# A change to a kernel

A Trainium2 kernel in raw Bass. Each change is traced through the code before it is run; then its result is given, and at the end why.

## The inputs

The reference program's inputs, by name, type and shape:

~~~text
L0_attn_x: float32 [2, 1024, 128]
L0_attn_Wg_w: float32 [128, 128]
L0_attn_Wg_b: float32 [128]
L0_attn_Wr_w: float32 [128, 128]
L0_attn_Wr_b: float32 [128]
L0_attn_Wk_w: float32 [128, 128]
L0_attn_Wk_b: float32 [128]
L0_attn_Wv_w: float32 [128, 128]
L0_attn_Wv_b: float32 [128]
L0_attn_Wo_w: float32 [128, 128]
L0_attn_Wo_b: float32 [128]
L0_attn_mg: float32 [128]
L0_attn_mr: float32 [128]
L0_attn_mk: float32 [128]
L0_attn_mv: float32 [128]
L0_attn_w: float32 [16, 8]
L0_attn_u: float32 [16, 8]
L0_ffn_Wqkv: float32 [6, 128, 3072]
L0_ffn_q_scale: float32 [6, 64]
L0_ffn_k_scale: float32 [6, 64]
L0_ffn_Wo: float32 [6, 1024, 128]
L0_ffn_ln_g: float32 [6, 128]
L0_ffn_ln_b: float32 [6, 128]
L0_ffn_W1: float32 [6, 128, 682]
L0_ffn_b1: float32 [6, 682]
L0_ffn_W2: float32 [6, 341, 128]
L0_ffn_b2: float32 [6, 128]
L0_c: float32 [2, 128]
L0_wmod: float32 [128, 768]
L1_attn_w_qkv: float32 [3072, 128]
L1_attn_w_out: float32 [128, 1024]
L1_attn_rel_bias: float32 [255, 16]
L1_ffn_gate_w: float32 [128, 8]
L1_ffn_w1: float32 [8, 128, 512]
L1_ffn_b1: float32 [8, 512]
L1_ffn_w2: float32 [8, 512, 128]
L1_ffn_b2: float32 [8, 128]
L1_c: float32 [2, 128]
L1_wmod: float32 [128, 768]
~~~

## The kernel

This version passes the check below. Parts that the changes do not touch are left out, as marked.

~~~python
from contextlib import ExitStack
import concourse.bass as bass
import concourse.mybir as mybir
F32 = mybir.dt.float32
BF16 = mybir.dt.bfloat16
F32R = mybir.dt.float32r
U32 = mybir.dt.uint32
ALU = mybir.AluOpType
ACT = mybir.ActivationFunctionType
AX = mybir.AxisListType
P = 128
B = 2
N = 1024
TOK = B * N
CH = 512
NCH = TOK // CH
PAD = 33
LAYERS = 6
HEADS = 16
HD = 64
PAIRS = HEADS // 2
WIN = 32
BLK = 128
WPB = BLK // WIN
SLOTS = TOK // BLK
INNER = HEADS * HD
FF = 341
FB = 3
# ... lines 29 to 34 left out
def build(nc, A, out):
    with ExitStack() as whole:
# ... lines 37 to 40 left out
        bank = whole.enter_context(nc.psum_tensor("bank", [P, 8, CH], F32))
        x_main = sb("x_main", [P, B, N])
        h_in = sb("h_in", [P, B, PAD + N])
        h_mid = sb("h_mid", [P, B, PAD + N])
        ident = sb("ident", [P, P])
        mean_w = sb("mean_w", [P, P])
        eps = sb("eps", [P, 1])
        mod = sb("mod", [P, 2, 6, B])
# ... lines 49 to 60 left out
                S = type("S", (), first_sems)
# ... lines 62 to 112 left out
def time_mixing_and_local(nc, A, sb, sem, bank, ident, mean_w, eps, x_main, h_in, h_mid, mod, gate_a):
    ALL = LAYERS * SLOTS
    PAIR = 2 * BLK
    CHUNKS = ALL // 2
    BLOCKS = SLOTS // 2
    WCH = 6
    WS = 10
    with ExitStack() as ctx:
# ... lines 121 to 132 left out
        mask = buf("mask", [P, 2, PAIRS * HD], BF16)
        ident_b = buf("ident_b", [P, P], BF16)
        center_w = buf("center_w", [P, P])
# ... lines 136 to 138 left out
        qk = buf("qk", [P, 2, 2 * INNER])
        ssq = buf("ssq", [P, 2, 2 * HEADS])
        rn = buf("rn", [P, 2, 2 * HEADS])
        least = buf("least", [P, 2])
# ... lines 143 to 145 left out
        k_t = buf("k_t", [P, 2, PAIRS, WIN + BLK])
# ... lines 147 to 156 left out
        f_gate = buf("f_gate", [P, FB, PAIR])
        f_rstd, f_hid = f_squares, f_gate
        mask_f = f_squares[:, 0:2 * HD].rearrange("p (a k) -> p a k", a=2)
# ... lines 160 to 169 left out
        S = type("S", (), sems)
# ... lines 171 to 176 left out
        STEPS = range(-4, ALL + 5)
# ... lines 178 to 182 left out
        T = type("T", (), t_sems)
        numbers = [s.num for s in (*sems.values(), *t_sems.values())]
        vec = buf("vec", [P, 14])
# ... lines 186 to 189 left out
        neg_b = vec[:, 13:14]
        def rows(t, n):
            return t.rearrange("p (a k) -> p a k", a=n)
        wmod = rows(v_tok[:, :, :, :].rearrange("p a b n -> p (a b n)")[:, 0:2 * 6 * P], 2)
        tm_w = rows(w_1[:, 1, 0:5 * P], 5)
        group_mean_w, g_center, g_mix = (w_2[:, 1, i, :] for i in range(3))
        stat = rows(prob[:, :, :, :, :].rearrange("p a h b k -> p (a h b k)"), NCH)
        mixed = v[:, :, :, :, :].rearrange("p r w h d -> p (r w h d)").rearrange("p (r i n) -> p r i n", r=2, i=4)
# ... lines 198 to 205 stand in the diff
        def live(g):
            return 0 <= g < ALL
        def even(i, back):
            c = (i - back) // 2
            return c if (i - back) % 2 == 0 and 0 <= c < CHUNKS else None
        def tokens(t, g):
            lo = PAD + g % SLOTS // 2 * BLK
# ... lines 213 to 290 left out
        with nc.Block(no_gpsimd_drain=True) as blk:
            @blk.sync
            def _(sp):
# ... lines 294 to 304 left out
                def load_scale(layer, i):
# ... lines 306 to 309 left out
                    if i == 0:
                        sp.dma_start(qk_scale[:, r, 0, :], src.to_broadcast([P, 2 * HD])).then_inc(s_scale[r], 16)
                    else:
                        a, h = (i - 1) // 2, (i - 1) % 2
                        to, at = HD * a + 32 * h, HD * a + 32 - 32 * h
                        sp.dma_start(qk_scale[:, r, 1, to:to + 32], src[:, at:at + 32].to_broadcast([P, 32]))\
                          .then_inc(s_scale[r], 16)
                def load_x(c):
                    if c >= BLOCKS:
                        sp.wait_ge(S.ff_out, c - BLOCKS + 1)
                    if c >= 2:
                        sp.wait_ge(S.staged, c - 1)
                    for f, back in halves:
# ... lines 323 to 328 stand in the diff
                        for par in range(2):
                            lo = HD * par
                            sp.dma_start(v[lo:lo + WIN, g % 2, 0, :, :], v[lo + WIN:lo + 2 * WIN, g % 2, WPB - 1, :, :])\
                              .then_inc(S.look, 16)
                    for par in range(2):
                        lo = HD * par
                        src = v_tok[:, g % 2, par, :].rearrange("p (h d) -> p h d", d=HD)
                        sp.dma_start(v[lo + WIN:lo + 2 * WIN, g % 2, 0, :, :], src[0:WIN]).then_inc(s_v[g % 2], 16)
# ... lines 337 to 364 left out
                sp.dma_start(group_mean_w, A["group_mean"]).then_inc(T.w, 16)
                load_w(0)
                load_w(1)
                sp.dma_start(mask_f, A["mask"]).then_inc(S.mask, 16)
# ... lines 369 to 373 left out
                    load_layer(0, n)
                for k in range(2, WCH):
                    load_w(k)
# ... lines 377 to 389 stand in the diff
                    if live(i + 1):
                        load_v(i + 1)
                    if even(i, 3) is not None:
                        load_f_x(even(i, 3))
# ... lines 394 to 416 left out
            def _(pool):
                def split_low(k):
                    pool.wait_ge(S.w_high, k + 1)
                    pool.tensor_tensor(w_low[:, k % WS, :], w_raw[:, k % 2, :], w_high[:, k % WS, :].bitcast(F32),
                                       ALU.subtract).then_inc(S.w_low, 1)
# ... lines 422 to 438 left out
                def rotate(g, a):
# ... lines 440 to 453 left out
                    pool.tensor_tensor(qr[:, g % 2, half], qr[:, g % 2, half], t_sin[:, :], ALU.add).then_inc(S.rotated, 1)
                def clear_look(g):
                    pool.wait_ge(S.scores, g - 1)
                    pool.memset(k_t[:, g % 2, :, 0:WIN], 0.0).then_inc(S.k_cleared, 1)
                def add_bias(n):
                    if n == 0:
                        pool.wait_ge(T.mod, 3)
                    pool.wait_ge(T.a_mean, n + 1)
                    pool.tensor_scalar(piece(x_main, n), piece(x_main, n), bias_gated[:, n % 2:n % 2 + 1], None, ALU.add)\
# ... lines 463 to 473 stand in the diff
                    add_bias(n)
# ... lines 475 to 496 stand in the diff
                        split_low(k)
                    if live(i + 1):
                        rotate(i + 1, 0)
                    c = even(i, -3)
# ... lines 501 to 514 left out
            def _(pe):
# ... lines 516 to 524 left out
                def project_qk(g, j):
                    if j == 0:
                        pe.wait_ge(S.staged, g // 2 + 1)
                    project(g, ("qk", g, j), WCH * (g // SLOTS) + j).then_inc(S.proj, 1)
                def project_v(g, par):
                    project(g, ("v", g, par), WCH * (g // SLOTS) + 4 + par).then_inc(S.v_proj, 1)
                def turn_qk(g, j):
                    if j % 2 == 0:
                        pe.wait_ge(S.rotated, 2 * g + j // 2 + 1)
                    wait_free(pe, "turn", g, j)
                    for n in range(4):
                        mm = pe.transpose(bank[:, turn_bank("turn", g, j), n * P:(n + 1) * P],
                                          qr[:, g % 2, (4 * j + n) * P:(4 * j + n + 1) * P], ident[:, :])
                    mm.then_inc(S.turned, 1)
# ... lines 539 to 546 stand in the diff
                        pe.wait_ge(S.av_out, 2 * (g - 2) + 1)
                    for par in range(2):
                        pe.matmul(bank[:, score_bank(g, par), :], ident_b[:, :], mask[:, 1 if has_look(g) else 0, :],
                                  start=True, stop=False, skip_group_check=True)
                    for hp in range(PAIRS):
# ... lines 552 to 630 left out
                def modulation(la):
                    pe.wait_ge(T.wmod, 16)
                    pe.wait_ge(T.silu, 1)
                    for j in range(6):
                        mm = pe.matmul(bank[:, 6 + la, j * B:(j + 1) * B], wmod[:, la, j * P:(j + 1) * P], c_silu[:, la, :],
                                       start=True, stop=True)
                    mm.then_inc(T.mod_mm, 1)
                def first_mean(n):
# ... lines 639 to 642 left out
                    pe.matmul(bank[:, n, :], center_w[:, :], piece(x_main, n), start=True, stop=True).then_inc(T.a_mean, 1)
                def first_var(n):
                    pe.wait_ge(T.a_squared, n + 1)
# ... lines 646 to 725 stand in the diff
                        if live(i + 2):
                            project_qk(i + 2, j)
                    if even(i, 5) is not None:
                        variance(even(i, 5))
                    if live(i - 2):
# ... lines 731 to 753 left out
            def _(act):
                def split_high(k):
                    act.wait_ge(s_w[k % 2], 16 * (k // 2 + 1))
                    wait_place(act, k)
                    act.copy(w_high[:, k % WS, :], w_raw[:, k % 2, :]).then_inc(S.w_high, 1)
                def empty_qk(g, j):
# ... lines 760 to 763 left out
                    act.copy(qk[:, g % 2, j * CH:(j + 1) * CH], bank[:, turn_bank("qk", g, j), :]).then_inc(S.proj_out, 1)
                def square_qk(g):
                    act.wait_ge(S.proj_out, 4 * (g + 1))
                    if g >= 2:
                        act.wait_ge(S.turned, 4 * (g - 1))
                    act.activation(qr[:, g % 2, :], qk[:, g % 2, :], ACT.Square).then_inc(S.squared, 1)
# ... lines 770 to 776 stand in the diff
                    act.wait_ge(S.clamped, g + 1)
                    act.activation(rn[:, g % 2, :], rn[:, g % 2, :], ACT.Ln, bias=least[:, 1:2]).then_inc(S.ln, 1)
                    act.wait_ge(S.ln, g + 1)
                    act.activation(rn[:, g % 2, :], rn[:, g % 2, :], ACT.Exp, scale=-0.5).then_inc(S.inv_norm, 1)
                def empty_v(g, par):
# ... lines 782 to 784 left out
                    act.copy(v_tok[:, g % 2, par, :], bank[:, turn_bank("v", g, par), :]).then_inc(S.v_out, 1)
# ... lines 786 to 828 left out
                def gate(c):
                    layer = c // BLOCKS
                    for j in range(FB):
# ... lines 832 to 835 left out
                        act.activation(f_gate[0:m, j, :], bank[0:m, turn_bank("up", c, j), 0:PAIR], ACT.Gelu,
                                       bias=lvec[0:m, layer % 2, 6 + j:7 + j]).then_inc(S.gated, 1)
                    act.preload_act_table_set("natural_log_exp_and_others")
                def first_square(n):
                    act.wait_ge(T.a_mean, n + 1)
                    act.activation(stat[:, n, :], bank[:, n, :], ACT.Square).then_inc(T.a_squared, 1)
                def first_rstd(n):
                    act.wait_ge(T.a_var, n + 1)
# ... lines 844 to 887 stand in the diff
                act.preload_act_table_set("natural_log_exp_and_others")
                act.wait_ge(T.consts, 4)
# ... lines 890 to 892 left out
                    first_rstd(n)
                act.wait_ge(T.w, 48)
# ... lines 895 to 929 stand in the diff
                            empty_turned(i, j)
                        if live(i + 2):
                            empty_qk(i + 2, j)
                    if live(i - 2):
                        empty_att(i - 2, 0)
                        empty_att(i - 2, 1)
                    if even(i, 5) is not None:
                        inverse_dev(even(i, 5))
                    for k in splits_at(i):
                        if k % WCH < 4:
                            split_high(k)
                    if live(i + 1):
                        empty_v(i + 1, 0)
                    if live(i - 1):
                        empty_prob(i - 1, 0)
                        empty_prob(i - 1, 1)
                    if even(i, 5) is not None:
# ... lines 947 to 952 stand in the diff
                        exponent(i)
                    if even(i, 5) is not None:
# ... lines 955 to 960 stand in the diff
                        if k % WCH >= 4:
                            split_high(k)
            @blk.vector
            def _(dve):
# ... lines 965 to 1028 left out
                def hidden(c, j):
                    n, m = FB * c + j, FROWS[j]
                    dve.wait_ge(S.gated, n + 1)
                    dve.scalar_tensor_tensor(out=f_hid[0:m, j, :], in0=bank[0:m, turn_bank("up", c, j), PAIR:2 * PAIR],
                                             scalar=lvec[0:m, c // BLOCKS % 2, 3 + j:4 + j], in1=f_gate[0:m, j, :],
                                             op0=ALU.add, op1=ALU.mult).then_inc(S.hidden, 1)
                def finish(c):
                    dve.wait_ge(S.down, c + 1)
                    if c % BLOCKS < BLOCKS - 1:
                        dve.wait_ge(s_x[(c + 1) % 2], 32 * ((c + 1) // 2 + 1))
                    dve.scalar_tensor_tensor(out=block(h_in, c),
# ... lines 1040 to 1049 stand in the diff
                    dve.wait_ge(T.gate_steps, 3 * la + 1)
                    dve.tensor_scalar(a, a, -1.0, None, ALU.add).then_inc(T.gate_steps, 1)
                    dve.wait_ge(T.gate_steps, 3 * la + 2)
                    dve.tensor_tensor(g, g, a, ALU.mult).then_inc(T.gate_steps, 1)
                    dve.wait_ge(T.gate_steps, 3 * la + 3)
                    dve.scalar_tensor_tensor(out=g, in0=g, scalar=0.25, in1=a, op0=ALU.max, op1=ALU.mult).then_inc(T.mod, 1)
                def first_scale(n):
                    if n == 0:
                        dve.wait_ge(T.mod, 1)
# ... lines 1059 to 1064 stand in the diff
                        dve.wait_ge(T.proj_g, n - 1)
                        dve.wait_ge(T.mix, 3 * (n - 1))
                    dve.tensor_tensor(diff[:, n % 2, :], piece(h_mid, n, PAD), piece(h_mid, n, PAD, 1), ALU.subtract)\
                       .then_inc(T.diff, 1)
                    dve.wait_ge(T.diff, n + 1)
                def mix(n, i, used):
                    if n >= 2:
                        dve.wait_ge(used, n - 1)
                    share = 5 + (2, 3, 1)[i]
                    dve.scalar_tensor_tensor(out=mixed[:, n % 2, i, :], in0=diff[:, n % 2, :], scalar=vec[:, share:share + 1],
                                             in1=piece(h_mid, n, PAD, 1), op0=ALU.mult, op1=ALU.add).then_inc(T.mix, 1)
                def keys_values(n):
                    if n >= 2:
# ... lines 1078 to 1084 stand in the diff
                        dve.wait_ge(T.decay, 2)
                    else:
                        dve.wait_ge(T.scan, n)
                    dve.wait_ge(T.kv, n + 1)
                    dve.tensor_tensor_scan(acc[:, n, :], decay[:, 1:2].to_broadcast([P, CH]), kv[:, n % 2, :],
                                           0.0 if n < 2 else acc[:, n - 2, CH - 1:CH], ALU.mult, ALU.add).then_inc(T.scan, 1)
                def receive(n):
                    dve.wait_ge(T.scan, n + 1)
                    dve.scalar_tensor_tensor(out=kv[:, n % 2, :], in0=kv[:, n % 2, :], scalar=vec[:, 10:11], in1=acc[:, n, :],
# ... lines 1094 to 1160 stand in the diff
                        shift_scores(i, 0)
                    if even(i, 5) is not None:
                        norm(even(i, 5))
                    if even(i, 6) is not None:
                        finish(even(i, 6))
                    if live(i):
# ... lines 1167 to 1172 stand in the diff
                        for j in range(FB):
                            hidden(even(i, 5), j)
                    if live(i - 2):
                        add_residual(i - 2)
                    if live(i - 1):
# ... lines 1178 to 1180 left out
def full_attention(nc, A, sb, sem, bank, ident, h_in, padded, x_chunk, mod):
    QB = N // P
    PER = B * QB
    UNITS = PAIRS * PER
    HALVES = PAIRS * B
    UPQ = 4
# ... lines 1187 to 1192 left out
    with ExitStack() as ctx:
# ... lines 1194 to 1222 left out
        S = type("S", (), sems)
# ... lines 1224 to 1277 left out
        STEPS = range(UNITS + 2 * UPQ)
        with nc.Block(no_gpsimd_drain=True) as block:
# ... lines 1280 to 1327 left out
            def _(pool):
# ... lines 1329 to 1354 left out
                def add(n):
# ... lines 1356 to 1379 left out
            def _(pe):
# ... lines 1381 to 1426 left out
                def weigh_v(q, s):
# ... lines 1428 to 1432 left out
                    for kb in range(KB // UPQ * s, KB // UPQ * (s + 1)):
                        for a in range(4):
                            rows = slice(32 * a, 32 * a + 32)
# ... lines 1436 to 1442 left out
                def spread_inverse(q):
# ... lines 1444 to 1446 left out
                    for a in range(4):
                        rows = slice(32 * a, 32 * a + 32)
# ... lines 1449 to 1484 left out
            def _(act):
# ... lines 1486 to 1510 left out
                def exponent(u):
# ... lines 1512 to 1518 left out
                    act.activation(prob[:, u % 2, 0, :], bank[:, 0:2, :].rearrange("p a n -> p (a n)"), ACT.Exp,
                                   bias=neg_max[:, u % 2, 0:1], accum_out=sums[:, 0:1]).then_inc(S.probs, 1)
# ... lines 1521 to 1523 left out
                    for part in range(2):
                        act.activation(prob[:, u % 2, 1, CH * part:CH * part + CH], bank[:, 2 + part, :], ACT.Exp,
                                       bias=neg_max[:, u % 2, 1:2], accum_out=sums[:, 1 + part:2 + part]).then_inc(S.probs, 1)
# ... lines 1527 to 1629 left out
def experts(nc, A, sb, sem, bank, ident, h_in, x_main, mod, out):
    CHUNKS = EXPERTS * NCH
    with ExitStack() as ctx:
# ... lines 1633 to 1666 left out
        S = type("S", (), {n: sem(f"s_ex_{n}") for n in names})
# ... lines 1668 to 1676 left out
        with nc.Block(no_gpsimd_drain=True) as block:
            @block.sync
            def _(sp):
# ... lines 1680 to 1705 left out
                rows = out.rearrange("b (t p) d -> p (b t) d", p=P)
# ... lines 1707 to 1717 left out
                def split_low(e):
                    r = e % 2
                    pool.wait_ge(S.w_high, 2 * e + 1)
                    pool.tensor_tensor(w1_low[:, r, :], w1[:, r, :], w1_high[:, r, :].bitcast(F32), ALU.subtract)\
                        .then_inc(S.w_low, 1)
                    pool.wait_ge(S.w_high, 2 * e + 2)
                    pool.tensor_tensor(w2_low[:, r, :, :], w2[:, r, :, :], w2_high[:, r, :, :].bitcast(F32), ALU.subtract)\
                        .then_inc(S.w_low, 1)
# ... lines 1726 to 1794 left out
                def split_high(e):
                    r = e % 2
                    act.wait_ge(s_w1[r], 16 * (e // 2 + 1))
                    if e >= 2:
                        act.wait_ge(S.up, EFB * NCH * (e - 1))
                    act.copy(w1_high[:, r, :], w1[:, r, :]).then_inc(S.w_high, 1)
                    act.wait_ge(s_w2[r], 16 * (e // 2 + 1))
                    if e >= 2:
                        act.wait_ge(S.down, NCH * (e - 1))
                    act.copy(w2_high[:, r, :, :], w2[:, r, :, :]).then_inc(S.w_high, 1)
# ... lines 1805 to 1927 left out
    scale = np.power(base[None, :], power[:, None]).astype(f)
    qk = np.stack([scale * f(8.0), f(1.0) / scale], 1)
# ... lines 1930 to 1936 left out
    key = np.arange(HD)
# ... lines 1938 to 1940 left out
    mask = np.where(np.stack([start, allowed], 1), f(0), f(-1e30)).astype(f)
# ... lines 1942 to 2005 left out
~~~

## The check

Each version is built for the chip and then run in the instruction-level simulator with its race detector on. The run must end, and the outputs must be finite and agree with the reference within bounds. A version can fail by a data race, a semaphore race, a deadlock, NaN or inf, wrong values, a read of memory that it has not written, or a refusal by the build. The simulator fills memory that was never written with NaN and refuses most reads of bytes that still belong to an earlier tile.

## Change 1, to the kernel above

~~~diff
--- before.py
+++ after.py
@@ -198,8 +198,13 @@
         diff, key = (rows(q_t[:, i, :, :].rearrange("p h t -> p (h t)"), 2) for i in range(2))
         acc = rows(prob_t[:, :, :, :].rearrange("p r h t -> p (r h t)"), NCH)
         kv = rows(w_o[:, 1, :, :].rearrange("p h t -> p (h t)"), 2)
-        gates = rows(qk[:, 0, :], NCH)
-        g_stat = rows(qk[:, 1, :], NCH)
+        gates = mixed[:, :, 3, :]
+        g_stat = stat
+        b_stat = f_gate[:, 0:2, :].rearrange("p a t -> p (a t)")
+        KEY, VALUE = (0, 0, 0, 0), (1, 1, 1, 1)
+        RECEIVE, GATE = (2, 2, 0, 0), (3, 3, 1, 1)
+        GROUP_MEAN, GROUP_VAR = (4, 4, 2, 2), (5, 5, 7, 7)
+        OUTPUT, SECOND_VAR = (6, 6, 0, 0), (3, 3, 1, 1)
         def piece(t, n, lead=0, back=0):
             lo = lead + n // 2 * CH - back
             return t[:, n % 2, lo:lo + CH]
@@ -323,6 +328,9 @@
                         sp.dma_start(x_s[f, c % 2, :, :], block(h_in, c, back, f)).then_inc(s_x[c % 2], 16)
                 def load_v(g):
                     sp.wait_ge(S.v_out, 2 * (g + 1))
+                    if g == 0:
+                        sp.wait_ge(S.cleared, 5)
+                        sp.wait_ge(T.sum, NCH)
                     if g >= 2:
                         sp.wait_ge(S.av, g - 1)
                     if has_look(g):
@@ -377,13 +385,14 @@
                 sp.wait_ge(T.out, 2)
                 load_x(0)
                 load_x(1)
-                sp.wait_ge(T.out, NCH)
                 for i in STEPS:
                     for layer in range(1, LAYERS):
                         for j, at in enumerate((-13, -12, -9, -7, -5, -3)):
                             if i == SLOTS * layer + at:
                                 load_w(WCH * layer + j)
                     if even(i, -5) is not None and even(i, -5) >= 2:
+                        if even(i, -5) == BLOCKS // 2:
+                            sp.wait_ge(T.out, NCH)
                         load_x(even(i, -5))
                     if live(i + 2) and has_look(i + 2):
                         look_back(i + 2)
@@ -463,11 +472,16 @@
                         .then_inc(T.biased, 1)
                 def bound_exponent(n):
                     pool.wait_ge(T.e, n + 1)
-                    pool.tensor_scalar(gates[:, n, :], gates[:, n, :], 3e38, None, ALU.min).then_inc(T.e_min, 1)
+                    pool.tensor_scalar(gates[:, n % 2, :], gates[:, n % 2, :], 3e38, None, ALU.min).then_inc(T.e_min, 1)
                 pool.memset(mean_w[:, :], 1.0 / P).then_inc(T.consts, 1)
                 pool.memset(eps[:, :], LN_EPS).then_inc(T.consts, 1)
                 pool.memset(h_in[:, :, 0:PAD], 0.0).then_inc(T.consts, 1)
                 pool.memset(h_mid[:, :, 0:PAD - 1], 0.0).then_inc(T.consts, 1)
+                pool.memset(least[:, 0:1], -1e-24).then_inc(S.cleared, 1)
+                pool.wait_ge(S.cleared, 1)
+                pool.memset(least[:, 1:2], 1e-24).then_inc(S.cleared, 1)
+                pool.wait_ge(S.cleared, 2)
+                pool.memset(k_t[:, :, :, 0:WIN], 0.0).then_inc(S.cleared, 1)
                 split_low(0)
                 split_low(1)
                 for n in range(NCH):
@@ -475,22 +489,22 @@
                 pool.wait_ge(S.tables, 32)
                 scale_tables(0)
                 scale_tables(1)
-                for n in range(NCH):
-                    bound_exponent(n)
-                    split_low(2 + n)
+                bound_exponent(0)
+                split_low(2)
+                bound_exponent(1)
+                split_low(3)
+                split_low(4)
+                bound_exponent(2)
+                split_low(5)
                 stage(0)
+                bound_exponent(3)
                 stage(1)
                 pool.wait_ge(T.proj_g, NCH)
                 pool.memset(h_mid[:, :, PAD - 1:PAD], 0.0).then_inc(T.h_cleared, 1)
-                pool.wait_ge(T.out, NCH)
-                pool.memset(k_t[:, :, :, 0:WIN], 0.0).then_inc(S.cleared, 1)
                 for par in range(2):
-                    pool.wait_ge(S.cleared, par + 1)
+                    pool.wait_ge(S.cleared, par + 3)
                     pool.memset(v[HD * par:HD * par + WIN, :, 0, :, :], 0.0).then_inc(S.cleared, 1)
-                pool.wait_ge(S.cleared, 3)
-                pool.memset(least[:, 0:1], -1e-24).then_inc(S.cleared, 1)
-                pool.wait_ge(S.cleared, 4)
-                pool.memset(least[:, 1:2], 1e-24).then_inc(S.cleared, 1)
+                pool.wait_ge(S.cleared, 5)
                 for i in STEPS:
                     late = [k for k in splits_at(i - 1) if k % WCH >= 4]
                     for k in late[0:1]:
@@ -539,8 +553,9 @@
                 def scores(g):
                     pe.wait_ge(S.turn_out, 4 * (g + 1))
                     if g == 0:
-                        pe.wait_ge(S.cleared, 3)
+                        pe.wait_ge(S.cleared, 5)
                         pe.wait_ge(S.cast, 3)
+                        pe.wait_ge(T.b_scaled, NCH)
                     if g >= 1:
                         pe.wait_ge(S.shifted, 2 * g)
                     if g >= 2:
@@ -646,80 +661,130 @@
                     if n >= 2:
                         pe.wait_ge(T.a_ln, n - 1)
                     pe.matmul(bank[:, 4 + n % 2, :], mean_w[:, :], stat[:, n, :], start=True, stop=True).then_inc(T.a_var, 1)
-                def mix_project(n, i, emptied, done):
+                def project_mixed(n, i, o, done):
+                    pe.wait_ge(T.mix, 3 * n + i + 1)
+                    pe.matmul(bank[:, o, :], tm_w[:, (2, 3, 1)[i], :], mixed[:, n % 2, i, :], start=True, stop=True)\
+                      .then_inc(done, 1)
+                def project_key(n):
                     if n == 0:
-                        pe.wait_ge(T.a_scaled, i + 1)
+                        pe.wait_ge(T.a_scaled, 1)
+                    elif n < 3:
+                        pe.wait_ge(T.key, n)
                     else:
-                        pe.wait_ge(emptied, n)
-                    pe.wait_ge(T.mix, 3 * n + i + 1)
-                    pe.matmul(bank[:, i, :], tm_w[:, (2, 3, 1)[i], :], mixed[:, n % 2, i, :], start=True, stop=True)\
-                      .then_inc(done, 1)
+                        pe.wait_ge(T.rw, 3)
+                    project_mixed(n, 0, KEY[n], T.proj_k)
+                def project_value(n):
+                    if n == 0:
+                        pe.wait_ge(T.a_scaled, 2)
+                    elif n < 3:
+                        pe.wait_ge(T.kv, n)
+                    else:
+                        pe.wait_ge(T.e, 3)
+                    project_mixed(n, 1, VALUE[n], T.proj_v)
+                def project_receptance(n):
+                    if n == 0:
+                        pe.wait_ge(T.a_scaled, 3)
+                    elif n == 1:
+                        pe.wait_ge(T.rw, 1)
+                    else:
+                        pe.wait_ge(T.key, n + 1)
+                    project_mixed(n, 2, RECEIVE[n], T.proj_r)
                 def project_gate(n):
                     if n == 0:
                         pe.wait_ge(T.a_scaled, 4)
                         pe.wait_ge(T.made, 2)
+                    elif n == 1:
+                        pe.wait_ge(T.e, 1)
                     else:
-                        pe.wait_ge(T.e, n)
-                    pe.matmul(bank[:, 3, :], tm_w[:, 0, :], piece(h_mid, n, PAD, 1), start=True, stop=False)
-                    pe.matmul(bank[:, 3, :], g_mix, diff[:, n % 2, :], start=False, stop=True).then_inc(T.proj_g, 1)
+                        pe.wait_ge(T.kv, n + 1)
+                    pe.matmul(bank[:, GATE[n], :], tm_w[:, 0, :], piece(h_mid, n, PAD, 1), start=True, stop=False)
+                    pe.matmul(bank[:, GATE[n], :], g_mix, diff[:, n % 2, :], start=False, stop=True).then_inc(T.proj_g, 1)
                 def group_mean(n):
                     if n == 0:
                         pe.wait_ge(T.a_ln, 3)
+                    elif n == 2:
+                        pe.wait_ge(T.rw, 2)
                     else:
                         pe.wait_ge(T.gated, n)
                     pe.wait_ge(T.rw, n + 1)
-                    pe.matmul(bank[:, 4, :], g_center, kv[:, n % 2, :], start=True, stop=True).then_inc(T.g_mean, 1)
+                    pe.matmul(bank[:, GROUP_MEAN[n], :], g_center, kv[:, n % 2, :], start=True, stop=True).then_inc(T.g_mean, 1)
                 def group_var(n):
                     if n == 0:
                         pe.wait_ge(T.a_ln, 4)
                         pe.wait_ge(T.w, 48)
+                    elif n == 2:
+                        pe.wait_ge(T.mod_out, 2)
                     else:
                         pe.wait_ge(T.g_ln, n)
                     pe.wait_ge(T.g_squared, n + 1)
-                    pe.matmul(bank[:, 5, :], group_mean_w, g_stat[:, n, :], start=True, stop=True).then_inc(T.g_var, 1)
+                    pe.matmul(bank[:, GROUP_VAR[n], :], group_mean_w, g_stat[:, n, :], start=True, stop=True).then_inc(T.g_var, 1)
                 def project_output(n):
-                    if n >= 1:
+                    if n == 0:
+                        pe.wait_ge(T.mod_out, 1)
+                    elif n == 2:
+                        pe.wait_ge(T.rw, 4)
+                    else:
                         pe.wait_ge(T.b_scaled, n)
-                    else:
-                        pe.wait_ge(T.mod_out, 1)
                     pe.wait_ge(T.gated, n + 1)
-                    pe.matmul(bank[:, 6, :], tm_w[:, 4, :], kv[:, n % 2, :], start=True, stop=True).then_inc(T.o, 1)
+                    pe.matmul(bank[:, OUTPUT[n], :], tm_w[:, 4, :], kv[:, n % 2, :], start=True, stop=True).then_inc(T.o, 1)
                 def second_mean(n):
                     pe.wait_ge(T.x, n + 1)
-                    pe.matmul(bank[:, 6, :], center_w[:, :], piece(x_main, n), start=True, stop=True).then_inc(T.b_mean, 1)
+                    pe.matmul(bank[:, OUTPUT[n], :], center_w[:, :], piece(x_main, n), start=True, stop=True).then_inc(T.b_mean, 1)
                 def second_var(n):
-                    if n >= 1:
+                    if n == 0:
+                        pe.wait_ge(T.e, 2)
+                    elif n == 2:
+                        pe.wait_ge(T.e, 4)
+                    else:
                         pe.wait_ge(T.b_ln, n)
-                    else:
-                        pe.wait_ge(T.mod_out, 2)
                     pe.wait_ge(T.b_squared, n + 1)
-                    pe.matmul(bank[:, 7, :], mean_w[:, :], stat[:, n, :], start=True, stop=True).then_inc(T.b_var, 1)
+                    pe.matmul(bank[:, SECOND_VAR[n], :], mean_w[:, :], b_stat, start=True, stop=True).then_inc(T.b_var, 1)
                 for n in range(NCH):
                     first_mean(n)
                 modulation(0)
                 for n in range(NCH):
                     first_var(n)
                 modulation(1)
-                for s in range(NCH + 2):
-                    if s >= 2:
-                        project_output(s - 2)
-                    if 1 <= s <= NCH:
-                        group_mean(s - 1)
-                    if s < NCH:
-                        mix_project(s, 0, T.key, T.proj_k)
-                    if s >= 2:
-                        second_mean(s - 2)
-                    if s < NCH:
-                        mix_project(s, 1, T.kv, T.proj_v)
-                    if 1 <= s <= NCH:
-                        group_var(s - 1)
-                    if s >= 2:
-                        second_var(s - 2)
-                    if s < NCH:
-                        mix_project(s, 2, T.rw, T.proj_r)
-                        project_gate(s)
-                pe.wait_ge(T.b_scaled, NCH)
+                project_key(0)
+                project_value(0)
+                project_receptance(0)
+                project_gate(0)
+                group_mean(0)
+                project_key(1)
+                project_value(1)
+                group_var(0)
+                project_receptance(1)
+                project_gate(1)
+                project_output(0)
+                group_mean(1)
+                second_mean(0)
+                group_var(1)
+                second_var(0)
+                project_key(2)
+                project_value(2)
+                project_output(1)
+                project_receptance(2)
+                second_mean(1)
+                second_var(1)
+                project_gate(2)
+                group_mean(2)
+                project_key(3)
+                project_value(3)
+                group_var(2)
+                project_receptance(3)
+                project_gate(3)
+                pe.wait_ge(T.b_scaled, 2)
                 for i in STEPS:
+                    if i == -1:
+                        group_mean(3)
+                        project_output(2)
+                        second_mean(2)
+                        group_var(3)
+                        second_var(2)
+                    if i == 0:
+                        project_output(3)
+                        second_mean(3)
+                        second_var(3)
                     for j in range(4):
                         if live(i):
                             turn_qk(i, j)
@@ -770,7 +835,7 @@
                 def invert_norms(g):
                     act.wait_ge(S.sumsq, g + 1)
                     if g == 0:
-                        act.wait_ge(S.cleared, 5)
+                        act.wait_ge(S.cleared, 2)
                     if g >= 2:
                         act.wait_ge(S.normed, g - 1)
                     act.activation(rn[:, g % 2, :], ssq[:, g % 2, :], ACT.Relu, bias=least[:, 0:1]).then_inc(S.clamped, 1)
@@ -844,44 +909,44 @@
                     act.activation(stat[:, n, :], bank[:, 4 + n % 2, :], ACT.Ln, bias=eps[:, :]).then_inc(T.a_ln, 1)
                     act.wait_ge(T.a_ln, n + 1)
                     act.activation(stat[:, n, :], stat[:, n, :], ACT.Exp, scale=-0.5).then_inc(T.a_rstd, 1)
-                def first_shift(n):
-                    act.wait_ge(T.a_scaled, n + 1)
-                    act.activation(piece(h_mid, n, PAD), stat[:, n, :], ACT.Identity, bias=mod[:, 0, 0, n % 2:n % 2 + 1])\
-                       .then_inc(T.h, 1)
                 def keys(n):
                     if n >= 2:
                         act.wait_ge(T.kv, n - 1)
                     act.wait_ge(T.proj_k, n + 1)
-                    act.activation(key[:, n % 2, :], bank[:, 0, :], ACT.Identity, bias=vec[:, 2:3]).then_inc(T.key, 1)
+                    act.activation(key[:, n % 2, :], bank[:, KEY[n], :], ACT.Identity, bias=vec[:, 2:3]).then_inc(T.key, 1)
                 def gate_exponent(n):
                     if n == 0:
                         act.wait_ge(T.neg_b, 1)
+                    if n >= 2:
+                        act.wait_ge(T.sum, n - 1)
                     act.wait_ge(T.proj_g, n + 1)
-                    act.activation(gates[:, n, :], bank[:, 3, :], ACT.Exp, bias=neg_b, scale=-1.0).then_inc(T.e, 1)
+                    act.activation(gates[:, n % 2, :], bank[:, GATE[n], :], ACT.Exp, bias=neg_b, scale=-1.0).then_inc(T.e, 1)
                 def gate_log(n):
                     act.wait_ge(T.e_min, n + 1)
-                    act.activation(gates[:, n, :], gates[:, n, :], ACT.Ln, bias=1.0).then_inc(T.log, 1)
+                    act.activation(gates[:, n % 2, :], gates[:, n % 2, :], ACT.Ln, bias=1.0).then_inc(T.log, 1)
                 def group_square(n):
                     act.wait_ge(T.g_mean, n + 1)
-                    act.activation(g_stat[:, n, :], bank[:, 4, :], ACT.Square).then_inc(T.g_squared, 1)
+                    act.activation(g_stat[:, n, :], bank[:, GROUP_MEAN[n], :], ACT.Square).then_inc(T.g_squared, 1)
                 def group_log(n):
                     act.wait_ge(T.g_var, n + 1)
-                    act.activation(g_stat[:, n, :], bank[:, 5, :], ACT.Ln, bias=eps[:, :]).then_inc(T.g_ln, 1)
+                    act.activation(g_stat[:, n, :], bank[:, GROUP_VAR[n], :], ACT.Ln, bias=eps[:, :]).then_inc(T.g_ln, 1)
                 def group_rstd(n):
                     act.wait_ge(T.sum, n + 1)
                     act.activation(g_stat[:, n, :], g_stat[:, n, :], ACT.Exp, scale=-1.0).then_inc(T.g_rstd, 1)
                 def second_square(n):
+                    if n >= 1:
+                        act.wait_ge(T.out, n)
                     act.wait_ge(T.b_mean, n + 1)
-                    act.activation(stat[:, n, :], bank[:, 6, :], ACT.Square).then_inc(T.b_squared, 1)
+                    act.activation(b_stat, bank[:, OUTPUT[n], :], ACT.Square).then_inc(T.b_squared, 1)
                 def second_log(n):
                     act.wait_ge(T.b_var, n + 1)
-                    act.activation(stat[:, n, :], bank[:, 7, :], ACT.Ln, bias=eps[:, :]).then_inc(T.b_ln, 1)
+                    act.activation(b_stat, bank[:, SECOND_VAR[n], :], ACT.Ln, bias=eps[:, :]).then_inc(T.b_ln, 1)
                 def second_rstd(n):
                     act.wait_ge(T.b_ln, n + 1)
-                    act.activation(stat[:, n, :], stat[:, n, :], ACT.Exp, scale=-0.5).then_inc(T.b_rstd, 1)
+                    act.activation(b_stat, b_stat, ACT.Exp, scale=-0.5).then_inc(T.b_rstd, 1)
                 def second_shift(n):
                     act.wait_ge(T.b_scaled, n + 1)
-                    act.activation(piece(h_in, n, PAD), stat[:, n, :], ACT.Identity, bias=mod[:, 0, 3, n % 2:n % 2 + 1])\
+                    act.activation(piece(h_in, n, PAD), b_stat, ACT.Identity, bias=mod[:, 0, 3, n % 2:n % 2 + 1])\
                        .then_inc(T.out, 1)
                 act.wait_ge(T.c, 16)
                 act.activation(c_silu[:, :, :], c_t[:, :, :], ACT.Silu).then_inc(T.silu, 1)
@@ -895,35 +960,41 @@
                 act.activation(decay[:, 0:1], vec[:, 9:10], ACT.Exp).then_inc(T.decay, 1)
                 act.wait_ge(T.decay, 1)
                 act.activation(decay[:, 1:2], decay[:, 0:1], ACT.Exp, scale=-1.0).then_inc(T.decay, 1)
-                for n in range(NCH):
-                    first_shift(n)
-                for b in range(B):
-                    act.wait_ge(T.h, 3 + b)
-                    act.copy(h_mid[:, b, PAD - 1:PAD], h_mid[:, b, PAD + N - 1:PAD + N]).then_inc(T.wrap, 1)
                 split_high(0)
                 split_high(1)
-                for s in range(NCH + 2):
-                    if 1 <= s <= NCH:
-                        group_square(s - 1)
-                    if s < NCH:
-                        keys(s)
-                    if s >= 2:
-                        second_square(s - 2)
-                    if 1 <= s <= NCH:
-                        group_log(s - 1)
-                    if s >= 2:
-                        second_log(s - 2)
-                    if 1 <= s <= NCH:
-                        group_rstd(s - 1)
-                    if s >= 2:
-                        second_rstd(s - 2)
-                    if s < NCH:
-                        gate_exponent(s)
-                    if s >= 2:
-                        second_shift(s - 2)
-                    if s < NCH:
-                        gate_log(s)
-                        split_high(2 + s)
+                keys(0)
+                gate_exponent(0)
+                gate_log(0)
+                split_high(2)
+                group_square(0)
+                keys(1)
+                group_log(0)
+                group_rstd(0)
+                gate_exponent(1)
+                gate_log(1)
+                group_square(1)
+                second_square(0)
+                group_log(1)
+                second_log(0)
+                group_rstd(1)
+                second_rstd(0)
+                split_high(3)
+                second_shift(0)
+                keys(2)
+                split_high(4)
+                second_square(1)
+                second_log(1)
+                second_rstd(1)
+                second_shift(1)
+                gate_exponent(2)
+                split_high(5)
+                group_square(2)
+                keys(3)
+                gate_log(2)
+                group_log(2)
+                group_rstd(2)
+                gate_exponent(3)
+                gate_log(3)
                 for i in STEPS:
                     for j in range(4):
                         if live(i):
@@ -947,6 +1018,11 @@
                         shift_norm(even(i, 5))
                     if live(i + 2):
                         square_qk(i + 2)
+                    if i == -2:
+                        group_square(3)
+                        second_square(2)
+                        group_log(3)
+                        second_log(2)
                     if live(i + 1):
                         empty_v(i + 1, 1)
                     if live(i):
@@ -955,6 +1031,15 @@
                         gate(even(i, 5))
                     if live(i + 2):
                         invert_norms(i + 2)
+                    if i == -2:
+                        group_rstd(3)
+                        second_rstd(2)
+                        second_shift(2)
+                    if i == -1:
+                        second_square(3)
+                        second_log(3)
+                        second_rstd(3)
+                        second_shift(3)
                     if even(i, 4) is not None:
                         square(even(i, 4))
                     for k in splits_at(i):
@@ -1040,10 +1125,11 @@
                                              in0=bank[:, turn_bank("down", c, 0), 0:PAIR].rearrange("p (b t) -> p b t", b=B),
                                              scalar=lvec[:, c // BLOCKS % 2, 2:3], in1=block(h_mid, c),
                                              op0=ALU.add, op1=ALU.add).then_inc(S.ff_out, 1)
+                def empty_modulation(la):
+                    dve.wait_ge(T.mod_mm, la + 1)
+                    dve.tensor_copy(mod[:, la, :, :].rearrange("p j b -> p (j b)"), bank[:, 6 + la, 0:12]).then_inc(T.mod_out, 1)
                 def modulation(la):
                     scales, g, a = mod[:, la, 1::3, :], mod[:, la, 2::3, :], gate_a[:, la, :, :]
-                    dve.wait_ge(T.mod_mm, la + 1)
-                    dve.tensor_copy(mod[:, la, :, :].rearrange("p j b -> p (j b)"), bank[:, 6 + la, 0:12]).then_inc(T.mod_out, 1)
                     dve.wait_ge(T.mod_out, la + 1)
                     dve.tensor_scalar(scales, scales, 1.0, None, ALU.add).then_inc(T.mod, 1)
                     dve.tensor_scalar(a, g, 0.0, 2.0, ALU.is_ge, ALU.mult).then_inc(T.gate_steps, 1)
@@ -1059,6 +1145,12 @@
                     dve.wait_ge(T.a_rstd, n + 1)
                     dve.scalar_tensor_tensor(out=stat[:, n, :], in0=bank[:, n, :], scalar=mod[:, 0, 1, n % 2:n % 2 + 1],
                                              in1=stat[:, n, :], op0=ALU.mult, op1=ALU.mult).then_inc(T.a_scaled, 1)
+                    dve.wait_ge(T.a_scaled, n + 1)
+                    dve.tensor_scalar(piece(h_mid, n, PAD), stat[:, n, :], mod[:, 0, 0, n % 2:n % 2 + 1], None, ALU.add)\
+                       .then_inc(T.h, 1)
+                def wrap(b):
+                    dve.wait_ge(T.h, 3 + b)
+                    dve.tensor_copy(h_mid[:, b, PAD - 1:PAD], h_mid[:, b, PAD + N - 1:PAD + N]).then_inc(T.wrap, 1)
                 def differ(n):
                     dve.wait_ge(T.wrap, n + 1 if n < 2 else 2)
                     if n >= 2:
@@ -1078,7 +1170,7 @@
                         dve.wait_ge(T.o, n - 1)
                     dve.wait_ge(T.key, n + 1)
                     dve.wait_ge(T.proj_v, n + 1)
-                    dve.scalar_tensor_tensor(out=kv[:, n % 2, :], in0=bank[:, 1, :], scalar=vec[:, 3:4], in1=key[:, n % 2, :],
+                    dve.scalar_tensor_tensor(out=kv[:, n % 2, :], in0=bank[:, VALUE[n], :], scalar=vec[:, 3:4], in1=key[:, n % 2, :],
                                              op0=ALU.add, op1=ALU.mult).then_inc(T.kv, 1)
                 def scan(n):
                     if n == 0:
@@ -1094,67 +1186,96 @@
                                              op0=ALU.mult, op1=ALU.add).then_inc(T.wkv, 1)
                     dve.wait_ge(T.wkv, n + 1)
                     dve.wait_ge(T.proj_r, n + 1)
-                    dve.scalar_tensor_tensor(out=kv[:, n % 2, :], in0=bank[:, 2, :], scalar=vec[:, 1:2], in1=kv[:, n % 2, :],
+                    dve.scalar_tensor_tensor(out=kv[:, n % 2, :], in0=bank[:, RECEIVE[n], :], scalar=vec[:, 1:2], in1=kv[:, n % 2, :],
                                              op0=ALU.add, op1=ALU.mult).then_inc(T.rw, 1)
                 def add_logs(n):
                     dve.wait_ge(T.g_ln, n + 1)
                     dve.wait_ge(T.log, n + 1)
-                    dve.scalar_tensor_tensor(out=g_stat[:, n, :], in0=g_stat[:, n, :], scalar=0.5, in1=gates[:, n, :],
+                    dve.scalar_tensor_tensor(out=g_stat[:, n, :], in0=g_stat[:, n, :], scalar=0.5, in1=gates[:, n % 2, :],
                                              op0=ALU.mult, op1=ALU.add).then_inc(T.sum, 1)
                 def group_norm(n):
                     dve.wait_ge(T.g_rstd, n + 1)
-                    dve.tensor_tensor(kv[:, n % 2, :], bank[:, 4, :], g_stat[:, n, :], ALU.mult).then_inc(T.gated, 1)
+                    dve.tensor_tensor(kv[:, n % 2, :], bank[:, GROUP_MEAN[n], :], g_stat[:, n, :], ALU.mult).then_inc(T.gated, 1)
                 def add_output(n):
                     if n == 0:
                         dve.wait_ge(T.mod, 2)
                     dve.wait_ge(T.biased, n + 1)
                     dve.wait_ge(T.o, n + 1)
-                    dve.scalar_tensor_tensor(out=piece(x_main, n), in0=bank[:, 6, :], scalar=mod[:, 0, 2, n % 2:n % 2 + 1],
+                    dve.scalar_tensor_tensor(out=piece(x_main, n), in0=bank[:, OUTPUT[n], :], scalar=mod[:, 0, 2, n % 2:n % 2 + 1],
                                              in1=piece(x_main, n), op0=ALU.mult, op1=ALU.add).then_inc(T.x, 1)
                 def second_scale(n):
                     dve.wait_ge(T.b_rstd, n + 1)
-                    dve.scalar_tensor_tensor(out=stat[:, n, :], in0=bank[:, 6, :], scalar=mod[:, 0, 4, n % 2:n % 2 + 1],
-                                             in1=stat[:, n, :], op0=ALU.mult, op1=ALU.mult).then_inc(T.b_scaled, 1)
+                    dve.scalar_tensor_tensor(out=b_stat, in0=bank[:, OUTPUT[n], :], scalar=mod[:, 0, 4, n % 2:n % 2 + 1],
+                                             in1=b_stat, op0=ALU.mult, op1=ALU.mult).then_inc(T.b_scaled, 1)
                 dve.wait_ge(T.ident, 16)
                 dve.wait_ge(T.consts, 4)
                 dve.tensor_tensor(center_w[:, :], ident[:, :], mean_w[:, :], ALU.subtract).then_inc(T.center, 1)
+                empty_modulation(0)
                 modulation(0)
                 for n in range(NCH):
                     first_scale(n)
+                for b in range(B):
+                    wrap(b)
+                differ(0)
                 dve.wait_ge(T.w, 48)
+                mix(0, 0, T.proj_k)
+                mix(0, 1, T.proj_v)
+                mix(0, 2, T.proj_r)
                 dve.tensor_tensor(g_center, ident[:, :], group_mean_w, ALU.subtract).then_inc(T.made, 1)
                 dve.tensor_scalar(g_mix, tm_w[:, 0, :], vec[:, 5:6], None, ALU.mult).then_inc(T.made, 1)
                 dve.tensor_scalar(neg_b, vec[:, 0:1], -1.0, None, ALU.mult).then_inc(T.neg_b, 1)
                 dve.wait_ge(T.mod, 2)
                 dve.tensor_scalar(bias_gated[:, :], mod[:, 0, 2, :], vec[:, 4:5], None, ALU.mult).then_inc(T.mod, 1)
-                modulation(1)
-                for s in range(NCH + 2):
-                    if s < NCH:
-                        differ(s)
-                        mix(s, 0, T.proj_k)
-                    if s >= 2:
-                        add_output(s - 2)
-                    if s < NCH:
-                        mix(s, 1, T.proj_v)
-                        mix(s, 2, T.proj_r)
-                        keys_values(s)
-                        scan(s)
-                    if 1 <= s <= NCH:
-                        add_logs(s - 1)
-                    if s < NCH:
-                        receive(s)
-                    if s >= 2:
-                        second_scale(s - 2)
-                    if 1 <= s <= NCH:
-                        group_norm(s - 1)
-                dve.wait_ge(S.mask, 16)
-                for i in range(2):
-                    dve.tensor_copy(mask[:, i, :].rearrange("p (a k) -> p a k", a=PAIRS),
-                                    mask_f[:, i:i + 1, :].to_broadcast([P, PAIRS, HD])).then_inc(S.cast, 1)
-                dve.tensor_copy(ident_b[:, :], ident[:, :]).then_inc(S.cast, 1)
+                keys_values(0)
+                scan(0)
+                receive(0)
+                differ(1)
+                mix(1, 0, T.proj_k)
+                mix(1, 1, T.proj_v)
+                mix(1, 2, T.proj_r)
+                empty_modulation(1)
+                keys_values(1)
+                add_logs(0)
+                scan(1)
+                receive(1)
+                group_norm(0)
+                differ(2)
+                add_output(0)
+                mix(2, 0, T.proj_k)
+                mix(2, 1, T.proj_v)
+                mix(2, 2, T.proj_r)
+                add_logs(1)
+                group_norm(1)
+                second_scale(0)
+                add_output(1)
+                keys_values(2)
+                scan(2)
+                receive(2)
+                second_scale(1)
+                differ(3)
+                mix(3, 0, T.proj_k)
+                mix(3, 1, T.proj_v)
+                mix(3, 2, T.proj_r)
+                keys_values(3)
+                add_logs(2)
+                scan(3)
+                receive(3)
+                group_norm(2)
+                add_output(2)
                 for i in STEPS:
+                    if i == -1:
+                        add_logs(3)
+                        second_scale(2)
                     if live(i + 1):
                         normalise(i + 1)
+                    if i == -1:
+                        group_norm(3)
+                        add_output(3)
+                        dve.wait_ge(S.mask, 16)
+                        for a in range(2):
+                            dve.tensor_copy(mask[:, a, :].rearrange("p (a k) -> p a k", a=PAIRS),
+                                            mask_f[:, a:a + 1, :].to_broadcast([P, PAIRS, HD])).then_inc(S.cast, 1)
+                        dve.tensor_copy(ident_b[:, :], ident[:, :]).then_inc(S.cast, 1)
                     if live(i - 1):
                         sum_probs(i - 1)
                     if live(i):
@@ -1167,6 +1288,9 @@
                         shift_scores(i, 1)
                     if live(i + 2):
                         sum_squares(i + 2)
+                    if i == -1:
+                        second_scale(3)
+                        modulation(1)
                     if live(i - 1):
                         norm_att(i - 1, 0)
                     if even(i, 5) is not None:
~~~

### Trace

1. Hunks in order.
 - Views: `gates` moves from `qk` to `mixed[:, :, 3, :]` (part of `v`, 2 slots); `g_stat` becomes `stat` (part of `prob`); `b_stat` is `f_gate[:, 0:2]`, 2 × 256 = 512 columns. Bank tuples are added.
 - Sync: `load_v(0)` gains `S.cleared >= 5` and `T.sum >= 4`; `T.out >= NCH` moves from before the steps to `load_x(4)`.
 - Pool: the `least` and `k_t` memsets move earlier; the v memsets become counts 4 and 5; `bound_exponent` is interleaved with `split_low` and `stage`.
 - PE: `scores(0)` gains `T.b_scaled >= 4`; the loop is unrolled with bank tuples, and the tail of pieces 2 and 3 moves to i = -1 and 0.
 - ACT: `first_shift` and the wrap copy are removed; the order is unrolled, with tails at i = -2 and -1.
 - DVE: `empty_modulation` is split off; shift and wrap are added; the order is unrolled, with tails at i = -1; `modulation(1)` moves late.

2. Pieces 0 and 1 in PSUM.
 - Banks 0 to 3 open on `a_scaled` 1 to 4. Banks 4 and 5 open on `a_ln` 3 and 4, matching `4 + n % 2`. Bank 6 opens on `mod_out` 1.
 - `second_var(0)` enters bank 3. Does a gate remain there? It waits `T.e` 2, so both `gate_exponent(0)` and `(1)` have read bank 3.
 - Piece 1: bank 0 on `key` 1, bank 1 on `kv` 1, bank 2 on `rw` 1, bank 3 gate on `e` 1, bank 4 on `gated` 1, bank 5 on `g_ln` 1, bank 6 on `b_scaled` 1, bank 3 variance on `b_ln` 1. Each wait names the last reader.

3. Pieces 2 and 3.
 - Piece 2: key bank 0 (`key` 2), value bank 1 (`kv` 2), receptance bank 0 (`key` 3), gate bank 1 (`kv` 3), group mean bank 2 (`rw` 2, receptance 1's reader), variance bank 7 (`mod_out` 2).
 - Piece 3: key bank 0 (`rw` 3), value bank 1 (`e` 3), receptance bank 0 (`key` 4), gate bank 1 (`kv` 4), group mean bank 2 (`gated` 3), variance bank 7 (`g_ln` 3).
 - `project_output(2)`, bank 0, waits `rw` 4. `second_var(2)`, bank 1, waits `e` 4. Output 3 waits `b_scaled` 3 and variance 3 waits `b_ln` 3. All close.

4. Do the step projections collide with these tails? Before the loop PE waits `T.b_scaled, 2`, which frees banks 3 to 6. The tail keeps 0, 1, 2 and 7. `turn_bank` and `score_bank` are left out. `scores(0)` waits `b_scaled` 4, which follows `gated` 4 on DVE and `b_ln` 4, so the tail's reads are complete there. Printed lines show no collision; the mapping itself stays unseen.

5. SBUF reuse of `gates`. `gate_exponent(2)` writes slot 0 after `T.sum` 1, and `(3)` writes slot 1 after `T.sum` 2; `add_logs` is the reader. Mixed indices 0 to 2 do not touch index 3. The v memsets touch window 0 only, after `proj_g` 4. The Trainium skill (TensorE) has matmuls completing in program order, so `proj_k` 4 is also past. `load_v(0)` waits `cleared` 5 and `sum` 4. Closed.

6. `stat` shared by two statistics. `group_square(n)` overwrites `stat[:, n]`; the last earlier reader is the new DVE shift. `wrap(1)` waits `T.h` 4 before any `mix`, so `g_mean` follows every shift. The tail ends with `group_norm(3)` before `second_scale(3)`; `exponent(0)` needs scores, which wait `b_scaled` 4.

7. `b_stat` is one buffer for four pieces. `second_square(n)` waits `T.out` n, PE's read precedes `b_var`, and log, exp, scale and shift each have a wait. `gate(0)` first writes `f_gate` at i = 5. `mask_f` is in `f_squares`, a separate buffer. Closed.

8. `kv` slots: `keys_values(2)` waits `o` 1 and `keys_values(3)` waits `o` 2, the readers of the same slots. Slot 0 holds piece 2 through `o` 3, slot 1 holds piece 3 through `o` 4. Both live in `w_o[:, 1]`, and `tm_w` is in `w_1[:, 1]`. Could layer 1's load arrive during the tail, now that sync only waited `T.out` 2? Those load steps are left out; nothing printed puts one before i = 0.

9. Shift and wrap on DVE. The skill (VectorE) warns that a same-engine read after write needs a semaphore: `a_scaled` n+1 precedes the shift, `T.h` 3+b the wrap, `T.wrap` the difference. `differ(0)` waits wrap 1, and the `PAD-1` clear waits `proj_g` 4. Closed.

10. Deadlock before the steps.
 - DVE `add_output(0)` needs `o` 1; PE needs `gated` 1, given after `group_rstd(0)`. ACT `group_rstd(1)` needs `sum` 2, which DVE gives before `second_scale(0)`.
 - ACT `second_shift(1)` gives `out` 2; sync loads x 0; Pool `stage(0)` follows `bound_exponent(2)`, met by `e` 3 on ACT.
 - ACT `split_high(5)` precedes `gate_log(2)`; Pool bounds piece 2 before `split_low(5)`, and raw slot 1 was released by `split_low(3)`. No circle.

11. Deadlock at the boundary.
 - DVE `add_output(2)`, before its loop, waits `o` 3, which PE issues at i = -1. PE's i = -2 holds `project_qk(0, j)`, emptied by ACT at i = -2, with no printed DVE dependency. PE arrives.
 - ACT at i = -2: `square_qk(0)`, then `group_square(3)` on `g_mean` 4 (PE needs `gated` 3, `rw` 4), `second_square(2)` on `x` 3, then the logs. `invert_norms(0)` needs `sumsq` 1 from DVE i = -2 and `cleared` 2, early. `group_rstd(3)` needs `sum` 4, first at DVE i = -1; `second_shift(2)` needs `b_scaled` 3, next there.
 - DVE `add_output(3)` at i = -1 waits `o` 4 from PE i = 0. PE i = -1 needs only ACT's emptying and staged data among printed waits. ACT `second_square(3)` stands after `invert_norms(1)`, needing `sumsq` 2, which DVE gives after `add_output(3)` and before `second_scale(3)`. It unwinds.

12. Sync early reads. `load_x(0..3)` cover the first 512 tokens of both batches, written by pieces 0 and 1 (`out` 2). `load_x(4)` comes at i = 3, since (3+5)/2 = 4 = BLOCKS // 2, and waits `out` 4. `load_v(0)` at i = -1 waits `sum` 4, which needs nothing later from sync.

13. Counters. `cleared`: least 1 and 2, k_t 3, v 4 and 5, with a wait between each; ACT uses 2, PE 5. `T.mod`: 1 and 2 from `modulation(0)`, 3 from bias, 4 and 5 late. `gate_steps` for la = 1 starts at 4. Pool's new bound calls touch only SBUF. Consistent.

14. Weighing. No failing access is found. The riskiest changes are the step projections beside the tail, covered by `pe.wait_ge(T.b_scaled, 2)` and the wait in `scores(0)`, and `add_output(3)` before `sum_squares(1)`, closed by PE reaching i = 0 without DVE. The residue is unseen bank maps and layer 1 loads. The forecast is a pass.

Verdict before the run: it passes the check (chance of passing: 76 in 100).

### Result

The version passed the check. It also gave the right result on a Trainium2 chip.

## Why change 1 passed

A near version failed with a data race:

~~~text
RaceCondition: Single-core race (core 0)
READ(lt_vec) without proper synchronization with prior op WRITE(lt_vec) that updates s_tm_w to 32, but this READ only waited on s_tm_w >= 0. The prior op is SDMA packets on HWDGE queue of SP (qSPDynamicHW) engines 0,1,2,3,4,5,6,7,8,9,10,11,12,13,14,15 (#8 on engine 0).
Prior Instruction I-60 :  SP DMACopy out=[dt.float32@lt_vec_set:[[14, 128], [1, 11]]] in=[dt.float32@in_tm_vec_dram_set:[[11, 128], [1, 11]]] queue=qSPDynamicHW mode=Copy oob_is_err=True cce_op=AluOpType.bypass single_packet=False ant_dge_precooked=True  update:S[s_tm_w]+=16
[cut]
~~~

From that version to this one:

~~~diff
--- before.py
+++ after.py
@@ -505,4 +505,5 @@
                     pool.wait_ge(S.cleared, par + 3)
                     pool.memset(v[HD * par:HD * par + WIN, :, 0, :, :], 0.0).then_inc(S.cleared, 1)
+                pool.wait_ge(S.cleared, 5)
                 for i in STEPS:
                     late = [k for k in splits_at(i - 1) if k % WCH >= 4]
@@ -785,8 +786,4 @@
                         second_mean(3)
                         second_var(3)
-                    for j in range(4):
-                        if live(i):
-                            turn_qk(i, j)
-                for i in STEPS:
                     for j in range(4):
                         if live(i):
@@ -1221,8 +1218,8 @@
                     wrap(b)
                 differ(0)
+                dve.wait_ge(T.w, 48)
                 mix(0, 0, T.proj_k)
                 mix(0, 1, T.proj_v)
                 mix(0, 2, T.proj_r)
-                dve.wait_ge(T.w, 48)
                 dve.tensor_tensor(g_center, ident[:, :], group_mean_w, ALU.subtract).then_inc(T.made, 1)
                 dve.tensor_scalar(g_mix, tm_w[:, 0, :], vec[:, 5:6], None, ALU.mult).then_inc(T.made, 1)
~~~

The easiest place to break is the DVE prologue. The change pulls `differ(0)` and the three `mix(0, ...)` calls out of the old loop, which ran after `dve.wait_ge(T.w, 48)`. `differ(0)` reads only `h_mid`, so it may precede that wait. `mix` takes `vec[:, share:share + 1]` as its scalar, and the SP queue fills `vec` by DMA. The passing version keeps the wait between `differ(0)` and `mix(0, 0, T.proj_k)`.

The near version put it after all three `mix` calls. Its message names READ(lt_vec) against the DMA that brings `s_tm_w` to 32, with the read having waited only for 0. Hoisting the wait above the calls fits this exactly. By the code, `project_mixed` has no `T.w` wait before reading `tm_w`, so its wait on `T.mix` also carries that order from DVE; a failure there was not run. The deciding rule is the DMA page's: only the full completion count shows that data landed.

The near version also walked `STEPS` twice on PE. Its first walk called `turn_qk` before any `project_qk`, likely a hang, not run.

The remaining tails hold because each bank reuse waits for its last reader, such as `T.rw` 4 before output 2 enters bank 0.

The trace in hindsight. The forecast was right. Steps 2, 3, 5, 10 and 11 carried it, but step 9 passed from `differ(0)` without asking who fills `vec` before `mix`, the place the near version broke.
Step 11, "PE i = -1 needs only ACT's emptying and staged data among printed waits", is false: `group_mean(3)` waits `T.gated` 3 and `T.rw` 4, and `second_mean(2)` waits `T.x` 3, all from DVE.
Step 14, "PE reaching i = 0 without DVE", is false likewise. DVE gives these counts before `add_output(3)`, so no circle forms.
Step 4 left `turn_bank` and `score_bank` unseen, and step 8 the later-layer loads; the simulator pass settles both for the check.

To carry over. When unrolling a loop lets calls move ahead of a wait that stood before it, list every operand of each moved call, per-partition scalars included, and confirm that the wait for its DMA still comes first; also check consumers on other engines that rely on that wait indirectly.
